# A change to a kernel

A Trainium2 kernel in Tile for eight cores. Each change is traced through the code before it is run; then its result is given, and at the end why.

## The inputs

From the reference program:

~~~python
kernel_name = 'mk_adaln_d1_jaxref_r8_998096'
~~~

The reference program's inputs, by name, type and shape, before any split over the cores:

~~~text
L0_attn_x: bfloat16 [1, 2048, 128]
L0_attn_Wq: bfloat16 [128, 128]
L0_attn_Wk: bfloat16 [128, 128]
L0_attn_Wv: bfloat16 [128, 128]
L0_attn_Wo: bfloat16 [128, 128]
L0_ffn_w_g: bfloat16 [128, 8]
L0_ffn_c_fc: bfloat16 [8, 128, 512]
L0_ffn_c_proj: bfloat16 [8, 512, 128]
L0_c: bfloat16 [1, 128]
L0_wmod: bfloat16 [128, 768]
~~~

## The kernel

This version passes the check below.

~~~python
import ml_dtypes
import numpy as np
from concourse import bass, mybir
F32, BF, F16, U32 = mybir.dt.float32, mybir.dt.bfloat16, mybir.dt.float16, mybir.dt.uint32
ACT = mybir.ActivationFunctionType
ALU = mybir.AluOpType
AX = mybir.AxisListType
G8 = [list(range(8))]
BIG = 3.0e38
def input_shard_spec():
    return {"L0_attn_x": (None, ("core_a", "core_b", "hbm"), None)}
def _tables():
    q = np.arange(128)
    ch, i = q // 16, q % 16
    tok = 8 * i + ch
    const = np.zeros((128, 384), np.float16)
    const[q, (7 - ch) * 16 + i] = 1.0
    const[:, 128:256] = q[:, None] < q[None]
    const[:, 256:384] = 1.0
    c32 = np.zeros((128, 16), np.float32)
    c32[:, 0:4] = (q[:, None] // 8) % 4 == np.arange(4)[None]
    c32[:, 4:8] = (q[:, None] // 32) == np.arange(4)[None]
    c32[:, 8:16] = np.arange(8)[None]
    perm = np.zeros((128, 128), np.float16)
    perm[tok, q] = 1.0
    c1 = np.concatenate([perm.view(np.uint16), c32.view(np.uint16), np.eye(128, dtype=np.float16).view(np.uint16)], axis=1)
    inv = 1.0 / 10000.0 ** (np.arange(0, 8, 2) / 8.0)
    freq = inv[(q % 8) // 2]
    core = np.zeros((8, 128, 540), np.uint16)
    for c in range(8):
        ang = freq[:, None] * (256 * c + np.concatenate([tok, 128 + tok]))[None]
        cs = np.stack([np.cos(ang).reshape(128, 2, 128), np.sin(ang).reshape(128, 2, 128)], axis=2)
        core[c, :, 0:512] = cs.reshape(128, 512).astype(np.float16).view(np.uint16)
        core[c, :, 512:520] = np.broadcast_to((np.arange(8) < c)[None], (128, 8)).astype(np.float16).view(np.uint16)
        cm = np.where(tok[:, None] <= 8 * np.arange(16)[None] + c, BIG, 0.0)
        core[c, :, 520:536] = cm.astype(ml_dtypes.bfloat16).view(np.uint16)
        qtok = np.stack([128 * (8 * t + 7 - ch) + 8 * i + c for t in range(2)], axis=1).astype(np.float32)
        core[c, :, 536:540] = qtok.view(np.uint16)
    return const, c1, core
def kernel(tc, ins, outs):
    nc = tc.nc
    E = mybir.EngineType
    with tc.manual_schedule(engines={E.PE, E.Activation, E.DVE, E.Pool, E.SP}):
        _body(tc, ins, outs)
def _body(tc, ins, outs):
    nc = tc.nc
    V, S, P, T = nc.vector, nc.scalar, nc.gpsimd, nc.tensor
    x, out = ins["L0_attn_x"], outs[0]
    t_const, t_c1, t_core = _tables()
    d_const = nc.inline_tensor(t_const, name="t_const")
    d_c1 = nc.inline_tensor(t_c1, name="t_c1")
    d_core = nc.inline_tensor(t_core, name="t_core")
    U16 = mybir.dt.uint16
    with tc.sbuf_pool(name="sb", bufs=1) as sb, tc.psum_pool(name="ps", bufs=1) as ps:
        FB = 3
        def bank(b, shape, name, dtype=F32):
            return ps.tile(shape, dtype, name=name, offset=2048 * b)
        S.preload_act_table_set("natural_log_exp_and_others")
        xt = sb.tile([128, 2, 128], BF, name="xt")
        nc.sync.dma_start(out=xt[:], in_=x[0, :, :].rearrange("(t p) f -> p t f", p=128))
        c1 = sb.tile([128, 288], U16, name="c1")
        cc_ = sb.tile([128, 1], BF, name="c_col")
        S.dma_start(out=cc_[:], in_=ins["L0_c"][:, :].rearrange("o k -> k o"))
        wmod = sb.tile([128, 768], BF, name="wmod")
        nc.sync.dma_start(out=wmod[:], in_=ins["L0_wmod"][:, :])
        nc.sync.dma_start(out=c1[:], in_=d_c1[:, :])
        wk = sb.tile([128, 128], BF, name="wk")
        wq = sb.tile([128, 128], BF, name="wq")
        wv = sb.tile([128, 128], BF, name="wv")
        wo = sb.tile([128, 128], BF, name="wo")
        wg = sb.tile([128, 8], BF, name="wg")
        const = sb.tile([128, 384], F16, name="const")
        cfc = sb.tile([128, 8, 512], BF, name="cfc")
        cpj = sb.tile([128, 8, 4, 128], BF, name="cpj")
        core = sb.tile([128, 540], U16, name="core")
        nc.sync.dma_start(out=wk[:], in_=ins["L0_attn_Wk"][:, :])
        pid = S.partition_id()
        S.dma_start(out=core[:], in_=d_core[bass.ds(pid, 1), :, :].rearrange("o p f -> (o p) f"))
        nc.sync.dma_start(out=wq[:], in_=ins["L0_attn_Wq"][:, :])
        nc.sync.dma_start(out=wv[:], in_=ins["L0_attn_Wv"][:, :])
        nc.sync.dma_start(out=const[:], in_=d_const[:, :])
        nc.sync.dma_start(out=wo[:], in_=ins["L0_attn_Wo"][:, :])
        nc.sync.dma_start(out=wg[:], in_=ins["L0_ffn_w_g"][:, :])
        perm = c1[:, 0:128].bitcast(F16)
        ident = c1[:, 160:288].bitcast(F16)
        c32 = c1[:, 128:160].bitcast(F32)
        trig = core[:, 0:512].bitcast(F16).rearrange("p (b v k) -> p b v k", b=2, v=2)
        rmask = core[:, 512:520].bitcast(F16)
        cm = core[:, 520:536].bitcast(BF)
        qtok = core[:, 536:540].bitcast(F32)
        rev, low, ones = const[:, 0:128], const[:, 128:256], const[:, 256:384]
        wz = sb.tile([128, 128], F16, name="wz")
        V.memset(wz[:], 0.0)
        pw = bank(FB, [128, 512], "pw")
        def warm(n, m=4):
            for k in range(n):
                T.matmul(pw[:, 0 : 128 * m].rearrange("p (m k) -> p m k", m=m), lhsT=wz[:], rhs=wz[:].unsqueeze(1).to_broadcast([128, m, 128]), start=True, stop=True)
        eps = sb.tile([128, 1], F32, name="eps")
        V.memset(eps[:], 1e-5)
        addc = sb.tile([128, 4], F32, name="addc")
        V.memset(addc[:, 0:2], 0.0)
        V.memset(addc[:, 2:4], 1.0)
        mh = sb.tile([128, 1], F32, name="mh")
        V.memset(mh[:], -0.5)
        vv = sb.tile([128, 2, 16, 9], F16, name="vv")
        V.memset(vv[:, :, :, 8:9], 1.0)
        pad = {n: sb.tile([128, 32, 128], BF, name=f"pad{n}") for n in (96, 32, 64, 112, 16, 80, 48)}
        zero_pad = lambda e, n: e.memset(pad[n][:, :, n:128].bitcast(F32), 0.0)
        warm(8)
        zero_pad(V, 32)
        zero_pad(P, 96)
        zero_pad(P, 64)
        zero_pad(P, 112)
        st = sb.tile([128, 2, 6], F32, name="st")
        mv = sb.tile([128, 2, 2], F32, name="mv")
        rs = sb.tile([128, 2], F32, name="rs")
        e1 = sb.tile([128, 1], F32, name="e1")
        S.activation(e1[:], cc_[:], ACT.Exp, scale=-1.0)
        for t in range(2):
            V.bn_stats(st[:, t, :], xt[:, t, :])
            V.bn_aggr(mv[:, t, :], st[:, t, :])
            S.activation(rs[:, t : t + 1], mv[:, t, 1:2], ACT.Ln, bias=eps[:])
            S.activation(rs[:, t : t + 1], rs[:, t : t + 1], ACT.Exp, scale=-0.5)
        sc = sb.tile([128, 1], F16, name="sc")
        V.tensor_scalar(e1[:], e1[:], 1.0, None, ALU.add)
        V.reciprocal(e1[:], e1[:])
        V.tensor_tensor(sc[:], cc_[:], e1[:], ALU.mult)
        pm = bank(6, [128, 4], "pm")
        for n, b in enumerate((0, 3, 1, 4)):
            T.matmul(pm[:, n : n + 1], lhsT=wmod[:, 128 * b : 128 * b + 128], rhs=sc[:], start=(n == 0), stop=(n == 3), skip_group_check=True)
        mc = sb.tile([128, 4], F32, name="mc")
        sa, sbb, ca1, cb1 = (mc[:, k : k + 1] for k in range(4))
        xn = [sb.tile([128, 128], F16, name=f"xn{t}") for t in range(2)]
        hT = [sb.tile([128, 128], F16, name=f"hT{t}") for t in range(2)]
        for t in range(2):
            V.tensor_scalar(xn[t][:], xt[:, t, :], mv[:, t, 0:1], rs[:, t : t + 1], ALU.subtract, ALU.mult)
        warm(1, 1)
        pt = [bank(4 - FB + t, [128, 128], f"pt{t}") for t in range(2)]
        for t in range(2):
            T.matmul(pt[t][:], lhsT=xn[t][:], rhs=perm, start=True, stop=True)
            warm(1, 1)
        V.tensor_tensor(mc[:], pm[:], addc[:], ALU.add)
        V.tensor_scalar(hT[0][:], pt[0][:], ca1, sa, ALU.mult, ALU.add)
        S.activation(hT[1][:], pt[1][:], ACT.Identity, bias=sa, scale=ca1)
        def rotated(w, nm, e):
            r = sb.tile([128, 128], BF, name=nm)
            e.tensor_scalar(r[:, 0:128:2], w[:, 1:128:2], -1.0, None, ALU.mult)
            e.tensor_copy(r[:, 1:128:2], w[:, 0:128:2])
            return r
        mm = sb.tile([128, 4, 128], F16, name="mm")
        gm = sb.tile([128, 4, 128], F16, name="gm")
        scb = sb.tile([128, 128], F16, name="scb")
        g1 = sb.tile([128, 256], F32, name="g1")
        g2 = sb.tile([128, 256], F32, name="g2")
        g3 = sb.tile([128, 256], F32, name="g3")
        wkr, wqr = rotated(wk, "wkr", P), rotated(wq, "wqr", V)
        P.tensor_copy(scb[:], sc[:].to_broadcast([128, 128]))
        P.tensor_copy(mm[:], c32[:, 0:4].unsqueeze(2).to_broadcast([128, 4, 128]))
        P.tensor_copy(gm[:], c32[:, 4:8].unsqueeze(2).to_broadcast([128, 4, 128]))
        pk = bank(3 - FB, [128, 2, 128], "pk")
        pq = [bank(FB + 1 + v, [128, 256], f"pq{v}") for v in range(2)]
        pk1 = bank(6, [128, 2, 128], "pk1")
        T.matmul(pk[:, 0, :], lhsT=wk[:], rhs=hT[0][:], start=True, stop=False, skip_group_check=True)
        T.matmul(pk[:, 1, :], lhsT=wkr[:], rhs=hT[0][:], start=False, stop=True, skip_group_check=True)
        pqs = sb.tile([128, 2, 2, 128], F16, name="pqs")
        for v, w in enumerate((wq, wqr)):
            for b in range(2):
                T.matmul(pq[v][:, 128 * b : 128 * b + 128], lhsT=w[:], rhs=hT[b][:], start=(b == 0), stop=(b == 1), skip_group_check=True)
            S.activation(pqs[:, :, v, :], pq[v][:].rearrange("p (b k) -> p b k", b=2), ACT.Copy)
        T.matmul(pk1[:, 0, :], lhsT=wk[:], rhs=hT[1][:], start=True, stop=False, skip_group_check=True)
        T.matmul(pk1[:, 1, :], lhsT=wkr[:], rhs=hT[1][:], start=False, stop=True, skip_group_check=True)
        pv = bank(5 - FB, [128, 2, 128], "pv")
        for t in range(2):
            T.matmul(pv[:, t, :], lhsT=hT[t][:], rhs=wv[:], start=(t == 0), stop=(t == 1), skip_group_check=True)
        px = bank(4 - FB, [128, 2, 128], "px")
        for t in range(2):
            T.matmul(px[:, t, :], lhsT=xt[:, t, :], rhs=perm, start=(t == 0), stop=(t == 1), skip_group_check=True)
        prow = bank(7, [128, 256], "prow")
        T.matmul(prow[:, 0:128], lhsT=scb[:], rhs=wmod[:, 256:384], start=True, stop=False, skip_group_check=True)
        T.matmul(prow[:, 128:256], lhsT=scb[:], rhs=wmod[:, 640:768], start=False, stop=True, skip_group_check=True)
        warm(4)
        kT = [sb.tile([128, 128], F16, name=f"kT{b}") for b in range(2)]
        qT = sb.tile([128, 2, 128], F16, name="qT")
        tk = [sb.tile([128, 2, 128], F16, name=f"tk{b}") for b in range(2)]
        tq = sb.tile([128, 2, 2, 128], F16, name="tq")
        V.tensor_tensor(tk[0][:], pk[:], trig[:, 0, :, :], ALU.mult)
        V.tensor_tensor(kT[0][:], tk[0][:, 0, :], tk[0][:, 1, :], ALU.add)
        for v in range(2):
            V.tensor_tensor(tq[:, :, v, :], pqs[:, :, v, :], trig[:, :, v, :], ALU.mult)
        V.tensor_tensor(qT[:], tq[:, :, 0, :], tq[:, :, 1, :], ALU.add)
        S.activation(vv[:, :, :, 0:8], pv[:].rearrange("p t (h e) -> p t h e", e=8), ACT.Copy)
        xT = sb.tile([128, 256], BF, name="xT")
        S.activation(xT[:], px[:].rearrange("p t k -> p (t k)"), ACT.Copy)
        S.activation(g3[:], prow[:], ACT.Copy)
        K = [sb.tile([128, 8, 128], F16, name=f"K{b}") for b in range(2)]
        Vg = sb.tile([128, 8, 288], F16, name="Vg")
        Qg = sb.tile([128, 16, 16], F16, name="Qg")
        xg = sb.tile([128, 16, 16], BF, name="xg")
        a2a = dict(rearrange="R p (b S i) -> S p (R b) i", sizes={"b": 2, "S": 8, "i": 16})
        with tc.collective(replica_groups=G8, shared_outs=[K[0][:], Vg[:], Qg[:]], sems=3) as cc:
            s0, s2, s3 = cc.sems
            n0 = cc.remote_dma_broadcast_einops(K[0][:], kT[0][:], remote_sem=s0, repeat="R p f -> S p R f")
            n2 = cc.remote_dma_broadcast_einops(Qg[:], qT[:].rearrange("p b k -> p (b k)"), remote_sem=s2, **a2a)
            n3 = cc.remote_dma_broadcast_einops(Vg[:], vv[:].rearrange("p t h e -> p (t h e)"), remote_sem=s3, repeat="R p f -> S p R f")
            cc.wait_inc(s0, n0, acquire=[K[0][:]])
            cc.wait_inc(s2, n2, acquire=[Qg[:]])
            cc.wait_inc(s3, n3, acquire=[Vg[:]])
        def second_half():
            V.tensor_tensor(tk[1][:], pk1[:], trig[:, 1, :, :], ALU.mult)
            V.tensor_tensor(kT[1][:], tk[1][:, 0, :], tk[1][:, 1, :], ALU.add)
            with tc.collective(replica_groups=G8, shared_outs=[K[1][:], xg[:]], sems=2) as cc:
                s1, s4 = cc.sems
                n1 = cc.remote_dma_broadcast_einops(K[1][:], kT[1][:], remote_sem=s1, repeat="R p f -> S p R f")
                n4 = cc.remote_dma_broadcast_einops(xg[:], xT[:], remote_sem=s4, **a2a)
                cc.wait_inc(s1, n1, acquire=[K[1][:]])
                cc.wait_inc(s4, n4, acquire=[xg[:]])
        Vb = Vg[:].rearrange("p r (b h e) -> p (r b) h e", b=2, h=16)
        Q4 = sb.tile([128, 4, 2, 8, 16], F16, name="Q4")
        def q4(t):
            qs = Qg[:, (7, 15)[t] : (None, 7)[t] : -1, :].unsqueeze(1).to_broadcast([128, 4, 8, 16])
            V.tensor_tensor(Q4[:, :, t, :, :], qs, mm[:].rearrange("p m (c i) -> p m c i", c=8), ALU.mult)
        K4 = {}
        def k4(J, a=0, b=4):
            if a == 0:
                K4[J] = sb.tile([128, 4, 128], F16, name=f"K4_{J}")
            V.tensor_tensor(K4[J][:, a:b, :], K[J % 2][:, J // 2, :].unsqueeze(1).to_broadcast([128, b - a, 128]), gm[:, a:b, :], ALU.mult)
        grow = sb.tile([128, 128], F16, name="grow")
        wog = sb.tile([128, 128], F16, name="wog")
        cpg = sb.tile([128, 8, 4, 128], F16, name="cpg")
        lowr = sb.tile([128, 8, 128], F16, name="lowr")
        def rank_masks():
            P.tensor_tensor(lowr[:], ident.unsqueeze(1).to_broadcast([128, 8, 128]), rmask.unsqueeze(2).to_broadcast([128, 8, 128]), ALU.mult)
            P.tensor_tensor(lowr[:], lowr[:], low.unsqueeze(1).to_broadcast([128, 8, 128]), ALU.add)
        def gates():
            P.tensor_scalar(g1[:], g3[:], 0.25, None, ALU.max)
            P.tensor_scalar(g2[:], g3[:], -0.25, None, ALU.min)
            P.tensor_scalar(g3[:], g3[:], 0.0, None, ALU.is_ge)
            P.tensor_tensor(g1[:], g1[:], g2[:], ALU.subtract)
            P.tensor_tensor(g1[:], g1[:], g3[:], ALU.mult)
            P.tensor_tensor(g2[:], g1[:], g2[:], ALU.add)
            P.tensor_tensor(wog[:], wo[:], g2[:, 0:128], ALU.mult)
            P.tensor_copy(grow[:], g2[:, 128:256])
        def cpscale(e):
            V.tensor_tensor(cpg[:, e, :, :], cpj[:, e, :, :], grow[:].unsqueeze(1).to_broadcast([128, 4, 128]), ALU.mult)
        acc = bank(6, [128, 2, 16, 9], "acc")
        acc = [acc[:, t, :, :] for t in range(2)]
        def pair(n):
            return [(8 - n // 16, 0), (16 - n // 16, 1)]
        plan = [[(0, 0)], [(0, 1)], pair(96), pair(64), pair(32), pair(112), [(2, 1)], [(4, 1)], [(6, 1)], pair(80), pair(48), pair(16),
                [(8, 1)], [(1, 1)], [(3, 1)], [(5, 1)], [(7, 1)]]
        units, chunks, streams = [], [], []
        for grp in plan:
            n = min((8 * (grp[0][1] + 1) - grp[0][0]) * 16, 128)
            us = [(J, t, h, n, 16 * k + h) for k, (J, t) in enumerate(grp) for h in range(16)]
            units += us
            if streams and streams[-1][-1][3] == n:
                streams[-1] += us
            else:
                streams.append(us)
        for k, us in enumerate(streams):
            n, m = us[0][3], len(us)
            parts = -(-m // (1536 // n))
            cuts = [m * i // parts for i in range(parts + 1)]
            if k == 0:
                cuts = [0, 4, 10, 20, 32]
            if k == len(streams) - 1:
                cuts = [*range(0, 61, 12), 69, 77, 80]
            for a, b in zip(cuts, cuts[1:]):
                chunks.append([(u, n * o) for o, u in enumerate(us[a:b])])
        NCH = len(chunks)
        UA = 3 * (NCH % 2)
        UB = 3 - UA
        def width(ci):
            return chunks[ci][-1][1] + chunks[ci][-1][0][3]
        place, prev = {0: FB, 1: FB + 1, 2: 3 - FB, NCH - 1: UA + 2}, UA
        for ci in range(NCH - 2, 2, -1):
            if chunks[ci][0][0][3] == 16:
                place[ci] = 7
            else:
                prev = place[ci] = 3 - prev
        assert place[3] == FB
        banks = lambda ci: set(range(place[ci], place[ci] - (-width(ci) // 512)))
        after = [max([j for j in range(ci) if banks(j) & banks(ci)], default=-1) for ci in range(NCH)]
        s_t, p_t = {}, {}
        def scores(ci, md=None):
            s = s_t[ci] = bank(place[ci], [128, -(-width(ci) // 512) * 512], f"s{ci}" if md is None else f"sf{ci}")
            segs = []
            for (J, t, h, n, _), o in chunks[ci]:
                a = 0
                while a < n:
                    b = min(n, a + 512 - (o + a) % 512)
                    segs.append([J, t, h, 1, a, b, o + a, n])
                    a = b
            runs = []
            for sg in segs:
                r = runs[-1] if runs else None
                if (r and r[0] == sg[0] and r[1] == sg[1] and r[2] // 4 == sg[2] // 4 and r[4] == 0 and sg[4] == 0
                        and r[5] == r[7] and sg[5] == sg[7] and r[6] // 512 == sg[6] // 512):
                    r[3] += 1
                else:
                    runs.append(list(sg))
            seen = set()
            for J, t, h, nh, a, b, o, n in runs:
                rhs = Q4[:, h % 4 : h % 4 + nh, t, :, :].rearrange("p m c i -> p m (c i)")[:, :, a:b]
                T.matmul(s[:, o : o + nh * (b - a)], lhsT=K4[J][:, h // 4, :], rhs=rhs, start=o // 512 not in seen, stop=True, skip_group_check=True)
                seen.add(o // 512)
                if md is not None:
                    T.matmul(s[:, o : o + nh * (b - a)], lhsT=md[2][:], rhs=md[t][:, h : h + nh, a:b], start=False, stop=True, skip_group_check=True)
        def exps(ci):
            (J, t, h0, n, k0), _ = chunks[ci][0]
            nu = len(chunks[ci])
            w = nu * n
            if n < 128:
                pd = pad[n][:, k0 : k0 + nu, :]
            else:
                pd = sb.tile([128, 12, 128], BF, name="p", tag="p", bufs=5)[:, 0:nu, :]
            p_t[ci] = [pd[:, k, :] for k in range(nu)]
            S.activation(pd[:, :, 0:n], s_t[ci][:, 0:w].rearrange("p (h q) -> p h q", q=n), ACT.Exp, scale=float(8 ** -0.5))
            diag = [k for k, (u, _) in enumerate(chunks[ci]) if u[0] // 8 == u[1] and u[3] == 16 * (8 - u[0] % 8)]
            if diag:
                pp = pd[:, diag[0] : diag[-1] + 1, n - 16 : n]
                V.tensor_tensor(pp, pp, cm.unsqueeze(1).to_broadcast([128, len(diag), 16]), ALU.min)
        pvq = []
        left = [sum(1 for w in units if w[1] == t) for t in range(2)]
        started = [False]
        def pvs(budget, ci=0):
            pvq.sort(key=lambda q: 0 if q[0][0][3] == 128 and q[2] < ci - 2 else 1 + q[0][0][1])
            while pvq and budget > 0:
                ((J, t, h, n, _), o), p, _ = pvq.pop(0)
                left[t] -= 1
                T.matmul(acc[t][:, h, :], lhsT=p, rhs=Vb[:, J, h, :], start=not started[0], stop=left[t] == 0, skip_group_check=True)
                started[0] = True
                budget -= 25.0
        x1 = [sb.tile([128, 128], F32, name=f"x1_{t}") for t in range(2)]
        iota8 = sb.tile([128, 8], U32, name="iota8")
        P.iota(iota8[:], [[1, 8]], channel_multiplier=0)
        h2T = [sb.tile([128, 128], F16, name=f"h2T{t}") for t in range(2)]
        oh = sb.tile([128, 2, 2, 8], F16, name="oh")
        ok = sb.tile([128, 32], F16, name="ok")
        okm = sb.tile([128, 2], F16, name="okm")
        okg = sb.tile([128, 8, 2], F16, name="okg")
        def in_range(t, rl):
            a = sb.tile([128, 16], F32, name=f"oka{t}")
            b = sb.tile([128, 16], F32, name=f"okb{t}")
            P.tensor_scalar(a[:], rl[:], 1e26, None, ALU.is_le)
            P.tensor_scalar(b[:], rl[:], 1e-30, None, ALU.is_ge)
            P.tensor_tensor(ok[:, 16 * t : 16 * t + 16], a[:], b[:], ALU.mult)
        dv = sb.tile([128, 2], F32, name="dv")
        pr = sb.tile([128, 2, 2], F32, name="pr")
        ohp = sb.tile([128, 2, 2, 8], F32, name="ohp")
        onT = [sb.tile([128, 128], F16, name=f"onT{t}") for t in range(2)]
        def epilogue(t):
            rl = sb.tile([128, 16], F32, name=f"rl{t}")
            V.reciprocal(rl[:], acc[t][:, :, 8])
            on = sb.tile([128, 16, 8], F16, name=f"on{t}")
            V.tensor_tensor(on[:], acc[t][:, :, 0:8], rl[:].unsqueeze(2).to_broadcast([128, 16, 8]), ALU.mult)
            yield
            po = bank(7, [128, 128], f"po{t}")
            T.matmul(po[:], lhsT=on[:].rearrange("p h e -> p (h e)"), rhs=rev, start=True, stop=True)
            V.tensor_copy(onT[t][:], po[:])
            yield
            px1 = bank(7, [128, 128], f"px1{t}")
            T.matmul(px1[:], lhsT=xg[:, 8 * t : 8 * t + 8, :].rearrange("p c i -> p (c i)"), rhs=ident, start=True, stop=False)
            T.matmul(px1[:], lhsT=onT[t][:], rhs=wog[:], start=False, stop=True)
            st2 = sb.tile([128, 6], F32, name=f"st2{t}")
            mv2 = sb.tile([128, 2], F32, name=f"mv2{t}")
            V.bn_stats(st2[:], px1[:])
            V.bn_aggr(mv2[:], st2[:])
            r2 = sb.tile([128, 1], F32, name=f"r2{t}")
            V.tensor_scalar(r2[:], mv2[:, 1:2], 1e-5, None, ALU.add)
            P.tensor_tensor(r2[:], r2[:], mh[:], ALU.pow)
            xc = sb.tile([128, 128], F16, name=f"xc{t}")
            V.tensor_scalar(xc[:], px1[:], mv2[:, 0:1], None, ALU.subtract)
            V.tensor_copy(x1[t][:], px1[:])
            yield
            dr = sb.tile([128, 128], F16, name=f"dr{t}")
            V.tensor_scalar(dr[:], ident, r2[:], None, ALU.mult)
            yield
            ph = bank(7, [128, 128], f"ph{t}")
            T.matmul(ph[:], lhsT=xc[:], rhs=dr[:], start=True, stop=True)
            V.tensor_scalar(h2T[t][:], ph[:], cb1, sbb, ALU.mult, ALU.add)
            yield
            in_range(t, rl)
            pl = bank(7, [128, 8], f"pl{t}")
            T.matmul(pl[:], lhsT=h2T[t][:], rhs=wg[:], start=True, stop=True)
            if t == 1:
                with nc.allow_low_precision("zeros and ones are exact in float16"):
                    V.tensor_reduce(okm[:], ok[:].rearrange("p (t h) -> p t h", t=2), AX.X, ALU.min)
            mx = sb.tile([128, 8], F32, name=f"mx{t}")
            mi = sb.tile([128, 8], U32, name=f"mi{t}")
            V.max(mx[:], pl[:])
            V.max_index(mi[:], mx[:], pl[:])
            V.tensor_tensor(oh[:, t, :, :], iota8[:].unsqueeze(1).to_broadcast([128, 2, 8]), mi[:, 0:2].unsqueeze(2).to_broadcast([128, 2, 8]), ALU.is_equal)
            V.tensor_tensor(dv[:, t : t + 1], mx[:, 0:1], mx[:, 1:2], ALU.subtract)
        f_t, g_t, y_t = {}, {}, {}
        turn = [UA, UB]
        def fc1(t, e2, k, f):
            for b in range(4):
                T.matmul(f[:, b, :], lhsT=cfc[:, 2 * e2 + k, 128 * b : 128 * b + 128], rhs=h2T[t][:], start=(b == 0), stop=(b == 3), skip_group_check=True)
        def fc(t, e2, ks=(0, 1)):
            if ks[0] == 0:
                turn.append(turn.pop(0))
                f = bank(turn[1], [128, 2, 4, 128], f"f{t}{e2}")
                f_t[t, e2] = [f[:, k, :, :] for k in range(2)] + [f]
            for k in ks:
                fc1(t, e2, k, f_t[t, e2][k])
        def fc_half(t, e2, k):
            f = bank((UA + 2, 6)[k], [128, 4, 128], f"fh{k}")
            f_t.setdefault((t, e2), []).append(f)
            fc1(t, e2, k, f)
        def gelu(t, e2, split=False):
            g = g_t[t, e2] = sb.tile([128, 2, 4, 128], BF, name="g", tag="g", bufs=6)
            f = f_t[t, e2]
            if split:
                for k in range(2):
                    S.activation(g[:, k, :, :], f[k][:], ACT.Gelu)
            else:
                S.activation(g[:], f[2][:], ACT.Gelu)
        def proj(t, e):
            if e % 4 == 0:
                y_t[t, e // 4] = bank({(0, 1): UA + 2, (1, 0): 6}.get((t, e // 4), UB + 2), [128, 4, 128], f"y{t}{e // 4}")
            if t == 1 and e >= 6:
                y_t[e] = bank(turn[0] + e - 6, [128, 128], f"y{e}")
            y, g = (y_t[e][:] if t == 1 and e >= 6 else y_t[t, e // 4][:, e % 4, :]), g_t[t, e // 2]
            for b in range(4):
                T.matmul(y, lhsT=g[:, e % 2, b, :], rhs=cpg[:, e, b, :], start=(b == 0 and (e % 4 == 0 or (t == 1 and e >= 6))), stop=(b == 3), skip_group_check=True)
        def proj2(t, e2):
            proj(t, 2 * e2)
            proj(t, 2 * e2 + 1)
        ym = sb.tile([128, 2, 128], BF, name="ym")
        wt, p_w = {}, {}
        def wmul(t, e0, n, act=False):
            p = sb.tile([128, n, 128], F16, name=f"wy{t}{e0}")
            p_w.update({(t, e0 + e): p[:, e, :] for e in range(n)})
            y = y_t[e0][:].unsqueeze(1) if t == 1 and e0 >= 6 else y_t[t, e0 // 4][:, e0 % 4 : e0 % 4 + n, :]
            if act:
                for e in range(n):
                    S.activation(p[:, e, :], y[:, e, :], ACT.Copy, scale=wt[t][:, e0 + e : e0 + e + 1])
            else:
                V.tensor_tensor(p[:], y, wt[t][:, e0 : e0 + n].unsqueeze(2).to_broadcast([128, n, 128]), ALU.mult)
            return p
        def wsum(es):
            s = bank(7, [128, 128], "sum1")
            for e in es:
                T.matmul(s[:], lhsT=ident, rhs=p_w[1, e], start=(e == es[0]), stop=(e == es[-1]))
            return s
        def fold(p, q):
            V.tensor_tensor(p[:], p[:], q[:], ALU.add)
            yield
            f = bank(UA + 2, [128, 128], "fold0")
            for e in range(4):
                T.matmul(f[:], lhsT=ident, rhs=p[:, e, :], start=(e == 0), stop=(e == 3))
            yield
            V.tensor_tensor(ym[:, 0, :], f[:], x1[0][:], ALU.add)
        def seventh():
            u = sb.tile([128, 128], F32, name="u")
            V.scalar_tensor_tensor(u[:], y_t[7][:], wt[1][:, 7:8], x1[1][:], ALU.mult, ALU.add)
            return u
        og = sb.tile([128, 8, 2, 16], F16, name="og")
        tot = sb.tile([128, 2, 2, 8], F16, name="tot")
        def exchange(t):
            with tc.collective(replica_groups=G8, shared_outs=[og[:], okg[:]][: t + 1], sems=t + 1) as cc:
                n1 = cc.remote_dma_broadcast_einops(og[:, :, t, :], oh[:, t, :, :].rearrange("p k e -> p (k e)"), remote_sem=cc.sems[0], repeat="R p f -> S p R f")
                if t == 1:
                    n2 = cc.remote_dma_broadcast_einops(okg[:], okm[:], remote_sem=cc.sems[1], repeat="R p f -> S p R f")
                cc.wait_inc(cc.sems[0], n1, acquire=[og[:]])
                if t == 1:
                    cc.wait_inc(cc.sems[1], n2, acquire=[okg[:]])
        def total(t):
            with nc.allow_low_precision("counts up to 8 are exact in float16"):
                V.tensor_reduce(tot[:, t, 0 : 2 - t, :].rearrange("p k e -> p (k e)"), og[:, :, t, 0 : 16 - 8 * t].rearrange("p r f -> p f r"), AX.X, ALU.add)
        def probs():
            S.activation(dv[:], dv[:], ACT.Tanh, scale=0.5)
            V.tensor_scalar(pr[:, :, 0], dv[:], 0.5, 0.5, ALU.mult, ALU.add)
            V.tensor_scalar(pr[:, :, 1], dv[:], -0.5, 0.5, ALU.mult, ALU.add)
            V.tensor_tensor(ohp[:], oh[:], pr[:].unsqueeze(3).to_broadcast([128, 2, 2, 8]), ALU.mult)
        okf = sb.tile([1, 1], F32, name="okf")
        okn = sb.tile([1, 1], U32, name="okn")
        def keeps():
            total(1)
            pkt = bank(7, [128, 48], "pkk")
            pkk, pf = pkt[:, 0:32].rearrange("p (t k e) -> p t k e", t=2, k=2), pkt[:, 32:48]
            for r in range(8):
                T.matmul(pkt[:, 0:32], lhsT=lowr[:, r, :], rhs=og[:, r, :, :].rearrange("p t f -> p (t f)"), start=(r == 0), stop=False, skip_group_check=True)
            T.matmul(pkk[:, 1, :, :], lhsT=ones, rhs=tot[:, 0, :, :], start=False, stop=False, skip_group_check=True)
            for t in range(2):
                T.matmul(pkk[:, :, 1, :], lhsT=ones, rhs=tot[:, t : t + 1, 0, :].to_broadcast([128, 2, 8]), start=False, stop=(t == 1), skip_group_check=True)
            T.matmul(pf, lhsT=ones, rhs=okg[:].rearrange("p r k -> p (r k)"), start=False, stop=True, skip_group_check=True)
            w2 = sb.tile([128, 2, 8], F32, name="w2")
            wkk = sb.tile([128, 2, 2, 8], F32, name="wkk")
            V.scalar_tensor_tensor(wkk[:], pkk, 639.5, ohp[:], ALU.is_lt, ALU.mult)
            V.tensor_reduce(okf[:], pf[0:1, :], AX.X, ALU.add)
            V.tensor_tensor(w2[:], wkk[:, :, 0, :], wkk[:, :, 1, :], ALU.add)
            V.tensor_copy(okn[:], okf[:])
            wt.update({t: w2[:, t, :] for t in range(2)})
        yg = [sb.tile([128, 8, 128], BF, name=f"yg{t}") for t in range(2)]
        ov = out[0, :, :].rearrange("(t p c) f -> t p c f", t=2, c=8)
        def finish():
            with tc.collective(replica_groups=G8, shared_outs=[yg[0][:], yg[1][:]], sems=2) as cc:
                s1, s2 = cc.sems
                n1 = cc.remote_dma_broadcast_einops(yg[0][:], ym[:, 0, :], remote_sem=s1, repeat="R p f -> S p R f")
                n2 = cc.remote_dma_broadcast_einops(yg[1][:], ym[:, 1, :], remote_sem=s2, repeat="R p f -> S p R f")
                cc.wait_inc(s1, n1, acquire=[yg[0][:]])
                cc.wait_inc(s2, n2, acquire=[yg[1][:]])
            for t in range(2):
                nc.sync.dma_start(out=ov[t], in_=yg[t][:])
        lastA = max(i for i, c in enumerate(chunks) if any(u[0][1] == 0 for u in c))
        need = {}
        for i, c in enumerate(chunks):
            for u in c:
                need.setdefault(u[0][0], i)
        k4(0, 0, 1)
        q4(0)
        scores(0)
        k4(0, 1, 4)
        q4(1)
        scores(1)
        second_half()
        for n in (16, 80, 48):
            zero_pad(P, n)
        emitted = 2
        done_k = {0}
        epA = None
        for ci in range(NCH):
            exps(ci)
            if ci == lastA + 4:
                next(epA)
            for J in need:
                if J not in done_k and need[J] <= ci + 5:
                    k4(J)
                    done_k.add(J)
            if ci == 1:
                gates()
                rank_masks()
            if ci >= 9 and ci < 17:
                cpscale(ci - 9)
            cols = 0
            while emitted < NCH and after[emitted] <= ci:
                cols += 0.515 * width(emitted) + 60
                scores(emitted)
                emitted += 1
            if ci >= lastA + 2 and ci != lastA + 4:
                next(epA, None)
            if ci == NCH - 1:
                fc(0, 0, (0,))
            if ci >= 1:
                pvq.extend((u, p, ci - 1) for u, p in zip(chunks[ci - 1], p_t.pop(ci - 1)))
            stale = sum(1 for q in pvq if q[0][0][3] == 128 and q[2] < ci - 2)
            spare = 0.833 * width(ci) + 50 - min(cols, 900)
            pvs(max(spare, 25.0 * stale), ci)
            if ci == 2:
                S.dma_start(out=cpj[:], in_=ins["L0_ffn_c_proj"][:, :, :].rearrange("e (b f) d -> f e b d", f=128))
            if ci == 4:
                S.dma_start(out=cfc[:], in_=ins["L0_ffn_c_fc"][:, :, :].rearrange("e d f -> d e f"))
            if ci == lastA + 1:
                pvs(25.0 * sum(1 for q in pvq if q[0][0][1] == 0), ci)
                assert not any(q[0][0][1] == 0 for q in pvq)
                epA = epilogue(0)
                next(epA)
        for _ in epA:
            pass
        pvq.extend((u, p, NCH - 1) for u, p in zip(chunks[NCH - 1], p_t.pop(NCH - 1)))
        pvs(1e9)
        exchange(0)
        epB = epilogue(1)
        next(epB)
        fc(0, 0, (1,))
        gelu(0, 0, split=True)
        fc(0, 1, (0,))
        next(epB)
        fc(0, 1, (1,))
        gelu(0, 1)
        fc_half(0, 2, 0)
        next(epB)
        total(0)
        fc_half(0, 2, 1)
        gelu(0, 2, split=True)
        proj(0, 0)
        next(epB)
        proj(0, 1)
        fc(0, 3)
        gelu(0, 3)
        proj(0, 2)
        next(epB)
        proj(0, 3)
        proj(0, 4)
        for _ in epB:
            pass
        exchange(1)
        fc(1, 0)
        gelu(1, 0)
        probs()
        proj(0, 5)
        fc(1, 1)
        gelu(1, 1)
        proj(0, 6)
        proj(0, 7)
        fc(1, 2)
        gelu(1, 2)
        keeps()
        proj(1, 0)
        fc(1, 3)
        gelu(1, 3, split=True)
        proj(1, 1)
        proj2(1, 1)
        p, q = wmul(0, 0, 4), wmul(0, 4, 4)
        fo = fold(p, q)
        next(fo)
        proj2(1, 2)
        wmul(1, 0, 4)
        wmul(1, 4, 2, True)
        proj(1, 6)
        wmul(1, 6, 1, True)
        next(fo)
        proj(1, 7)
        for _ in fo:
            pass
        u = seventh()
        s = wsum(range(7))
        V.tensor_tensor(ym[:, 1, :], s[:], u[:], ALU.add)
        finish()
        fl = nc.values_load(okn[0:1, 0:1], min_val=0, max_val=2048)
        with tc.If(fl < 2048):
            S.preload_act_table_set("natural_log_exp_and_others")
            neg = sb.tile([128, 128], BF, name="neg")
            V.memset(neg[:], -1.0)
            tok = sb.tile([128, 2048], F32, name="tok")
            P.iota(tok[:].rearrange("p (j s i) -> p j s i", j=16, s=8), [[128, 16], [1, 8], [8, 16]], channel_multiplier=0, allow_small_or_imprecise_dtypes=True)
            lim = sb.tile([128, 2048], F32, name="lim")
            big = sb.tile([128, 1024], F32, name="big")
            mxs = sb.tile([128, 2, 16, 2], F32, name="mxs")
            mrow = sb.tile([128, 2, 16], F32, name="mrow")
            mbf = sb.tile([128, 2, 16], BF, name="mbf")
            mrd = sb.tile([128, 2, 16], F32, name="mrd")
            md = [sb.tile([128, 16, 128], BF, name=f"md{t}") for t in range(2)] + [neg]
            for t in range(2):
                V.tensor_scalar(lim[:], tok[:], qtok[:, t : t + 1], 2.0, ALU.is_le, ALU.mult)
                V.tensor_scalar(lim[:], lim[:], -1.0, 1.5e38, ALU.add, ALU.mult)
                for h in range(16):
                    for b in range(t + 1):
                        pq2 = bank(3 * (h % 2), [128, 1024], f"pq2_{t}{h}{b}")
                        for k in range(8):
                            T.matmul(pq2[:, 128 * k : 128 * k + 128], lhsT=Q4[:, h % 4, t, :, :].rearrange("p c i -> p (c i)"), rhs=K4[8 * b + k][:, h // 4, :],
                                     start=(k % 4 == 0), stop=(k % 4 == 3), skip_group_check=True)
                        V.tensor_tensor(big[:], pq2[:], lim[:, 1024 * b : 1024 * b + 1024], ALU.min)
                        V.tensor_reduce(mxs[:, t, h, b : b + 1], big[:], AX.X, ALU.max)
                V.tensor_reduce(mrow[:, t, :], mxs[:, t, :, 0 : t + 1], AX.X, ALU.max)
            V.tensor_copy(mbf[:], mrow[:])
            V.tensor_copy(mrd[:], mbf[:])
            for t in range(2):
                V.tensor_tensor(md[t][:], ident.unsqueeze(1).to_broadcast([128, 16, 128]), mrd[:, t, :].unsqueeze(2).to_broadcast([128, 16, 128]), ALU.mult)
            accf = bank(6, [128, 2, 16, 9], "accf")
            acc = [accf[:, t, :, :] for t in range(2)]
            started[0] = False
            left[:] = [sum(1 for w in units if w[1] == t) for t in range(2)]
            for ci in range(NCH):
                scores(ci, md)
                exps(ci)
                pvq.extend((u, p, ci) for u, p in zip(chunks[ci], p_t.pop(ci)))
                pvs(1e9)
            for t in range(2):
                for _ in epilogue(t):
                    pass
            for t in range(2):
                exchange(t)
            total(0)
            probs()
            keeps()
            for t in range(2):
                for e2 in range(4):
                    fc(t, e2)
                    gelu(t, e2)
                    proj2(t, e2)
                p, q = wmul(t, 0, 4), wmul(t, 4, 4 - 2 * t)
                if t == 0:
                    for _ in fold(p, q):
                        pass
            wmul(1, 6, 1)
            u = seventh()
            s = wsum(range(7))
            V.tensor_tensor(ym[:, 1, :], s[:], u[:], ALU.add)
            finish()
~~~

## The check

Each version is built for the chip and then run in the instruction-level simulator with its race detector on. The run must end, and the outputs must be finite and agree with the reference within bounds. A version can fail by a data race, a semaphore race, a deadlock, NaN or inf, wrong values, a read of memory that it has not written, or a refusal by the build. The simulator fills memory that was never written with NaN and refuses most reads of bytes that still belong to an earlier tile. Tile gives a tile its slot at its first write; tiles of one tag take their slots in the order in which the code first writes them, while other ready work may be reordered; a deadlock over slots is found when the kernel is built.

## Change 1, to the kernel above

~~~diff
--- before.py
+++ after.py
@@ -301,8 +301,9 @@
                     runs.append(list(sg))
             seen = set()
             for J, t, h, nh, a, b, o, n in runs:
-                rhs = Q4[:, h % 4 : h % 4 + nh, t, :, :].rearrange("p m c i -> p m (c i)")[:, :, a:b]
-                T.matmul(s[:, o : o + nh * (b - a)], lhsT=K4[J][:, h // 4, :], rhs=rhs, start=o // 512 not in seen, stop=True, skip_group_check=True)
+                g = slice(32 * (h // 4), 32 * (h // 4) + 32)
+                rhs = Q4[g, h % 4 : h % 4 + nh, t, :, :].rearrange("p m c i -> p m (c i)")[:, :, a:b]
+                T.matmul(s[:, o : o + nh * (b - a)], lhsT=K[J % 2][g, J // 2, :], rhs=rhs, start=o // 512 not in seen, stop=True, skip_group_check=True)
                 seen.add(o // 512)
                 if md is not None:
                     T.matmul(s[:, o : o + nh * (b - a)], lhsT=md[2][:], rhs=md[t][:, h : h + nh, a:b], start=False, stop=True, skip_group_check=True)
~~~

### Trace

1. The diff has one hunk, in `scores`.
   - New name `g = slice(32 * (h // 4), 32 * (h // 4) + 32)`, a Python slice of partitions.
   - `rhs` becomes `Q4[g, ...]`, 32 partitions instead of 128.
   - `lhsT` becomes `K[J % 2][g, J // 2, :]`, shape [32, 128], instead of `K4[J][:, h // 4, :]`, shape [128, 128].
   - The output `s[...]`, its banks, `start` and `stop` are unchanged. No semaphore or pool tag is altered.

2. Is the arithmetic the same? `k4` forms `K[J % 2][:, J // 2, :]` times `gm[:, a:b, :]`. `gm` copies `c32[:, 4:8]`, which is `(q // 32) == np.arange(4)`. `K4[J][:, h // 4, :]` is therefore zero outside partitions 32(h//4) to 32(h//4)+31, which is exactly `g`. The dropped terms are products with zero, and `Q4` still carries the `h % 4` mask. Values agree, provided each matmul executes alone on its bank.

3. Are the new operands legal and written? For h = 0, 4, 8, 12 the slices start at 0, 32, 64, 96, and both operands share that start. The Trainium skill's TensorE page derives the row tile from where `lhsT` and `rhs` start and allows those four positions. Both are F16 in SBUF. `g` inside `scores` is local and shadows nothing read later there.

4. Is K ready when PE reads it directly? `cc.wait_inc(s0, n0, acquire=[K[0][:]])` precedes `scores(0)`; `second_half()` contains `cc.wait_inc(s1, n1, acquire=[K[1][:]])` and runs after `scores(1)`. Chunks 0 and 1 use only J = 0, so neither needs `K[1]`. Every odd J is emitted later, after the acquire in program order, and the tile access history covers PE as a reader. `K` has its own named tiles that nothing later overwrites. `K4` is still built and still read by the fallback's `pq2` matmuls.

5. Which row tiles write which banks? The first stream is J = 0, t = 0 then t = 1, 32 units at n = 128, with cuts `[0, 4, 10, 20, 32]`.
   - Chunk 0: h 0..3, one run, row tile 0, columns 0..511 of bank 3.
   - Chunk 1: h 4..7 is row tile 32 in bank 4; h 8, 9 is row tile 64 in bank 5. Separate banks.
   - Chunk 2: units 10..19, that is h 10..15 of t = 0 and h 0..3 of t = 1, at `place[2] = 3 - FB = 0`. Runs split when `r[2] // 4` changes: h 10, 11 (row tile 64) take columns 0..255, and h 12, 13 (row tile 96) take columns 256..511. Both lie in bank 0. Next, h 14, 15 use row tile 96 and h 0, 1 use row tile 0, both in bank 1.

6. Does anything order the two bank 0 writes? They are neighbouring `T.matmul` calls on one queue, with no wait between them and none needed for data. Formerly both used all 128 rows, so they were one full-array tile. Now they occupy disjoint row groups; the TensorE page describes such matmuls running concurrently, starts about 4 ns apart. The PSUM page says two TensorE writes from different row tiles of one tiling mode into one bank × quadrant raise a collision, with error 1004 at four or more fp32 columns each. Here M is 128, so all four quadrants are shared, and each writes 256 columns. Disjoint columns do not help, since the clash is by bank. Tile gives two TensorE instructions queue order only, which is insufficient across row tiles.

7. A middle case, the n = 96 stream: 32 units in two chunks of 16. The first has h 0..3 in columns 0..383 (row tile 0), then h 4 in 384..479 and the first 32 columns of h 5 in 480..511 (row tile 32). It shares a bank across row tiles again. In the last stream, the first cut of 12 units (h 0..11 of J = 8) fills one bank per group and is aligned; the next begins at h 12 and is aligned too. The fault therefore recurs in many chunks without reaching all.

8. The `start` flags: only the first run of each bank has `start=True`, and later runs write disjoint columns whose bits are cleared. In queue order that gives right sums, so no value fault arises separately.

9. Weighing: values, operands and the K acquires hold. The fault met first is chunk 2's pair of row-tile 64 and row-tile 96 matmuls into bank 0, unordered beyond the queue. The forecast is a PSUM bank conflict reported as a race. The remaining doubt is whether the simulator models concurrency between row tiles.

Verdict before the run: it fails with a data race (chance of passing: 21 in 100).

### Result

The version failed with a data race.

~~~text
concourse.bass_interp.WorkerRaceCondition: Worker process crashed during simulation: 2 (exit code 1), 3 (exit code 1), 4 (exit code 1), 5 (exit code 1), 6 (exit code 1), 7 (exit code 1)
Worker 2 raised bass_rust.PsumBankConflict: PSUM bank conflict (core 1): PE WRITE(s2_327) and the earlier PE WRITE(s2_327) both use PSUM bank 0, partitions 0-31, and nothing orders them: the earlier instruction is PE instruction #78 and engine PE is only synchronized with PE instructions through #70. PSUM collision: two Tensor Engine matmuls from different row tiles (stationary operands at SBUF partitions 64 and 96, tiling mode 32x128) write the same PSUM bank quadrant (partitions 0-127 and 0-127) without ordering. The PE array runs different row tiles of one tiling mode concurrently; on trn2  [cut]
Prior Instruction I-328 :  PE Matmult wait:S[Activation_88]>=10 out=[dt.float32@s2_327_set:[[1536, 128], [1, 256]]] in=[dt.float16@Q4_271_set+66048:[[1024, 32], [256, 2], [1, 128]], dt.float16@K0_257_set+65536:[[1024, 32], [1, 128]]] start_tensor_calc=True stop_tensor_calc=True tile_size=(32, 128) tile_position=(64, 0) ldweights=False  layer=timed_kernel
Current Instruction I-329 :  PE Matmult out=[dt.float32@s2_327_set+256:[[1536, 128], [1, 256]]] in=[dt.float16@Q4_271_set+98304:[[1024, 32], [256, 2], [1, 128]], dt.float16@K0_257_set+98304:[[1024, 32], [1, 128]]] start_tensor_calc=False stop_tensor_calc=True tile_size=(32, 128) tile_position=(96, 0) ldweights=False  layer=timed_kernel
Prior Instruction Traceback:
File "kernel.py", line 44, in kernel
_body(tc, ins, outs)
File "kernel.py", line 541, in _body
scores(emitted)
File "kernel.py", line 306, in scores
T.matmul(s[:, o : o + nh * (b - a)], lhsT=K[J % 2][g, J // 2, :], rhs=rhs, start=o // 512 not in seen, stop=True, skip_group_check=True
~~~

## Trying a fix

Steps 5 and 6 found this: `s2` in bank 0, instruction I-328 from partitions 64 (h 10, 11), I-329 from 96 (h 12, 13), PE synchronized only through #70. A bank written from several row tiles needs full-array `K4` operands; the fallback's score matmuls get the same treatment.

~~~diff
--- before.py
+++ after.py
@@ -301,8 +301,13 @@
                     runs.append(list(sg))
             seen = set()
+            tiles = {}
+            for r in runs:
+                tiles.setdefault(r[6] // 512, set()).add(r[2] // 4)
             for J, t, h, nh, a, b, o, n in runs:
-                g = slice(32 * (h // 4), 32 * (h // 4) + 32)
+                solo = md is None and len(tiles[o // 512]) == 1
+                g = slice(32 * (h // 4), 32 * (h // 4) + 32) if solo else slice(0, 128)
+                lhsT = K[J % 2][g, J // 2, :] if solo else K4[J][:, h // 4, :]
                 rhs = Q4[g, h % 4 : h % 4 + nh, t, :, :].rearrange("p m c i -> p m (c i)")[:, :, a:b]
-                T.matmul(s[:, o : o + nh * (b - a)], lhsT=K[J % 2][g, J // 2, :], rhs=rhs, start=o // 512 not in seen, stop=True, skip_group_check=True)
+                T.matmul(s[:, o : o + nh * (b - a)], lhsT=lhsT, rhs=rhs, start=o // 512 not in seen, stop=True, skip_group_check=True)
                 seen.add(o // 512)
                 if md is not None:
~~~

Within one score tile each bank is now written either from one row tile or by full-array matmuls, and a later tile on that bank waits for the exponential that read it. The masked and direct products are equal, `K4[J]` is built where it was, and no space is added. The new risk is full-array and 32-row matmuls alternating across banks, should the detector treat that change of tiling mode as unordered. Chance of passing: 88 in 100.

The patched version passed the check.

The patch cures the fault: no bank of a score tile now gets two row tiles, and the check passes (not run on a chip). It gives up part of the change: every bank that mixes groups of four heads stays on `K4` (at n = 64, for one, each bank holds eight heads), and so does the fallback, whose branch is not proven. "needs full-array `K4` operands" is too strong: for chunk 2, a cut at 8 instead of 10 would also separate the tiles.

## Why change 1 failed

The deciding rule is stated by the message and by the Trainium skill's PSUM page: different row tiles of one tiling mode may not write one bank and quadrant unsynchronised, and queue order alone is not enough. Before the change, `K4[J][:, h // 4, :]` took all 128 rows, so its zeros chose the group of four heads and queue order was enough. A chip would be harmed: the PSUM page records error 1004 for such writes at four or more fp32 columns.

The trace in hindsight. The forecast was right. Step 6, on the bank 0 pairing set out in step 5, decided it. Step 7's n = 96 case recounts correctly, but no run shows it: the failing run stopped in chunk 2, and the patched version puts such banks on `K4`. The result settles step 9's doubt: the simulator does check row tiles. Step 2's equality of values and step 4's direct reads of `K` were left open by the failing run; the patched version bears them out for the banks that still use 32 rows.

To carry over. When a change cuts a matmul's operands to a slice of the partitions, list which start partitions write each PSUM bank, and look for two different row tiles of one tiling mode in one bank and quadrant with nothing but PE queue order between.
